# A change to a kernel

A Trainium2 kernel in raw Bass. Each change is traced through the code before it is run; then its result is given, and at the end why.

## The inputs

From the reference program:

~~~python
kernel_name = 'mk_gnn_preln_d2_gnn_r32_82bd08'
~~~

The reference program's inputs, by name, type and shape:

~~~text
x: float32 [50000, 128]
src: int32 [50000]
dst: int32 [50000]
edge_attr_64: float32 [50000, 64]
edge_weight: float32 [50000]
node_vec: float32 [50000]
L0_gnn_W0: float32 [128, 128]
L0_gnn_b0: float32 [128]
L0_gnn_W1: float32 [128, 128]
L0_gnn_b1: float32 [128]
L0_gnn_W2: float32 [128, 128]
L0_gnn_b2: float32 [128]
L0_gnn_g0: float32 [128]
L0_gnn_be0: float32 [128]
L0_gnn_g1: float32 [128]
L0_gnn_be1: float32 [128]
L1_gnn_Wt: float32 [1, 64]
L1_gnn_bt: float32 [64]
L1_gnn_Wq1: float32 [128, 128]
L1_gnn_bq1: float32 [128]
L1_gnn_Wk1: float32 [128, 128]
L1_gnn_bk1: float32 [128]
L1_gnn_Wv1: float32 [128, 128]
L1_gnn_bv1: float32 [128]
L1_gnn_We1: float32 [128, 128]
L1_gnn_Wskip1: float32 [128, 128]
L1_gnn_bskip1: float32 [128]
L1_gnn_Wq2: float32 [128, 128]
L1_gnn_bq2: float32 [128]
L1_gnn_Wk2: float32 [128, 128]
L1_gnn_bk2: float32 [128]
L1_gnn_Wv2: float32 [128, 128]
L1_gnn_bv2: float32 [128]
L1_gnn_We2: float32 [128, 128]
L1_gnn_Wskip2: float32 [128, 128]
L1_gnn_bskip2: float32 [128]
~~~

## The kernel

This version passes the check below. Parts that the changes do not touch are left out, as marked.

~~~python
import math
from contextlib import ExitStack
import concourse.bass as bass
from concourse import mybir
F32 = mybir.dt.float32
I32 = mybir.dt.int32
U32 = mybir.dt.uint32
ALU = mybir.AluOpType
ACT = mybir.ActivationFunctionType
AX = mybir.AxisListType
P = 128
NJ = 8
EG = 7
HALF = NJ // 2
BANK = 512
HEADS = 4
EPS = 1e-5
W0COLS = 132
BIG = 1.0e38
NO_NODE = 65536
MAGIC = 1.5 * 2.0 ** 23
TWO_PI_HI = 6.28125
TWO_PI_LO = 2.0 * math.pi - TWO_PI_HI
class Steps:
    def __init__(self, sem, per_group):
        self.sem, self.per_group = sem, per_group
    def start(self, g):
        self.g, self.k = g, 0
    def mark(self, ins):
        ins.then_inc(self.sem, 1)
        self.k += 1
    def wait(self, eng):
        eng.wait_ge(self.sem, self.g * self.per_group + self.k)
    def end(self):
        assert self.k == self.per_group, (self.k, self.per_group)
class State:
    pass
def fresh_semaphores(nc, st, names, primed=None, gpsimd_dma=()):
    assert len(names) <= len(st.pool)
    nc.gpsimd.sem_clear(range(st.pool[0].num, st.pool[-1].num + 1))
    sems = dict(zip(names, st.pool))
    for name, credit in (primed or {}).items():
        nc.gpsimd.sem_inc(sems[name], credit)
    nc.all_engine_barrier()
    for name in gpsimd_dma:
        sems[name] = st.ctx.enter_context(nc.semaphore(f"{name}_{st.phase}"))
    return sems
def setup_phase(nc, st, a):
    N, E, EC, NR = st.N, st.E, st.EC, st.NR
# ... lines 50 to 52 left out
    with ExitStack() as ctx:
        sb = lambda n, sh, d=F32: ctx.enter_context(nc.sbuf_tensor(n, sh, d))
# ... lines 55 to 62 left out
        block = ctx.enter_context(nc.Block())
        n_w = 0
        @block.gpsimd
        def _(pool):
            nc.gpsimd.memset(zeros[:, :], 0.0).then_inc(s["fill"], 1)
            nc.gpsimd.memset(st.src_i[:, :], 0).then_inc(s["fill"], 1)
            nc.gpsimd.memset(dst_i[:, :], NO_NODE).then_inc(s["fill"], 1)
            nc.gpsimd.memset(next_i[:, :], NO_NODE + 1).then_inc(s["fill"], 1)
            nc.gpsimd.memset(st.ew[:, :], 0.0).then_inc(s["fill"], 1)
            nc.gpsimd.memset(st.nv[:, :], 0.0).then_inc(s["fill"], 1)
            nc.gpsimd.memset(st.ident[:, :], 0.0).then_inc(s["fill"], 1)
            nc.gpsimd.memset(st.tri[:, :], 1.0).then_inc(s["fill"], 1)
            nc.gpsimd.memset(st.ones[:, :], 1.0).then_inc(s["fill"], 1)
            nc.gpsimd.memset(st.eps[:, :], EPS).then_inc(s["fill"], 1)
            nc.gpsimd.memset(st.half_pi[:, :], math.pi / 2).then_inc(s["fill"], 1)
            pool.wait_ge(s["fill"], 11)
            nc.gpsimd.affine_select(out=st.ident[:, :], in_=st.ident[:, :], compare_op=ALU.not_equal, fill=1.0,
                                    base=0, pattern=[[-1, P]], channel_multiplier=1).then_inc(s["tri"], 1)
            nc.gpsimd.affine_select(out=st.tri[:, :], in_=st.tri[:, :], compare_op=ALU.is_gt, fill=0.0,
                                    base=0, pattern=[[1, P]], channel_multiplier=-1).then_inc(s["tri"], 1)
        @block.sync
        def _(sp):
            nonlocal n_w
            plain = [(st.w[0], a["L0_gnn_W0"]), (st.w[1], a["L0_gnn_W1"]), (st.w[2], a["L0_gnn_W2"])]
            for c in range(2):
                for j, name in enumerate(("Wk", "Wv", "Wq", "Wskip")):
                    plain.append((st.w4[:, c, j * P:(j + 1) * P], a[f"L1_gnn_{name}{c + 1}"]))
                    bias = a[f"L1_gnn_b{name[1:]}{c + 1}"]
                    plain.append((st.b4[:, c, j * P:(j + 1) * P],
                                  bias.rearrange("(o n) -> o n", o=1).broadcast_to([P, P])))
                plain.append((st.we[:, c * P:(c + 1) * P], a[f"L1_gnn_We{c + 1}"]))
            for layer in range(3):
                plain.append((st.b0[:, layer, :],
                              a[f"L0_gnn_b{layer}"].rearrange("(o n) -> o n", o=1).broadcast_to([P, P])))
            for j, name in enumerate(("g0", "be0", "g1", "be1")):
                plain.append((st.gb[:, j:j + 1], a[f"L0_gnn_{name}"].rearrange("(n o) -> n o", o=1)))
            TD = st.TD
            plain.append((st.wt[:, :], a["L1_gnn_Wt"].broadcast_to([P, TD])))
            plain.append((st.bt[:, :], a["L1_gnn_bt"].rearrange("(o n) -> o n", o=1).broadcast_to([P, TD])))
            for dst, src in plain:
                sp.dma_start(dst if isinstance(dst, bass.AP) else dst[:, :], src).then_inc(s["load"], 16)
            n_w = len(plain)
            sp.wait_ge(s["fill"], 11)
            edge_lists = [(st.src_i, a["src"]), (dst_i, a["dst"]), (st.ew, a["edge_weight"])]
            for tile, flat in edge_lists:
                sp.dma_start(tile[0:full, :],
                             flat[0:full * EC].rearrange("(p t) -> p t", t=EC)).then_inc(s["load2"], 16)
                sp.dma_start(tile[full:full + 1, 0:rest],
                             flat[full * EC:E].rearrange("(o t) -> o t", o=1)).then_inc(s["load2"], 16)
            with nc.allow_non_contiguous_dma(reason="one element per partition"):
                sp.dma_start(next_i[0:full, :],
                             a["dst"][EC:EC + (full - 1) * EC + 1:EC].rearrange("(p o) -> p o", o=1)
                             ).then_inc(s["load2"], 16)
            G, tail = st.NGROUPS - 1, st.TAILP
            nvv = st.nv[:, :].rearrange("p (g j) -> p g j", j=NJ)
            sp.dma_start(nvv[:, 0:G, :],
                         a["node_vec"][0:G * P * NJ].rearrange("(g p j) -> p g j", p=P, j=NJ)
                         ).then_inc(s["load2"], 16)
            sp.dma_start(nvv[0:tail, G, :],
                         a["node_vec"][G * P * NJ:N].rearrange("(p j) -> p j", j=NJ)).then_inc(s["load2"], 16)
            sp.wait_ge(s["load"], 16 * n_w)
            sp.wait_ge(s["load2"], 16 * 9)
        @block.scalar
        def _(act):
            act.dma_start(st.msg[0:E, :].rearrange("(p r) d -> p (r d)", p=16),
                          a["edge_attr_64"].rearrange("(p r) d -> p (r d)", p=16),
                          max_dma_last_dim=32768).then_inc(s["msgpad"], 16)
            act.wait_ge(s["fill"], 11)
            pad = (P * EC - E) * st.MD // 16
            act.dma_start(st.msg[E:P * EC, :].rearrange("(p r) d -> p (r d)", p=16),
                          zeros[0:16, 0:pad]).then_inc(s["msgpad"], 16)
            n = 0
            for table, width in ((st.agg0, W0COLS), (st.agg, P)):
                view = table.rearrange("(p r) d -> p (r d)", p=P)
                piece = EC * width // 8
                for k in range(8):
                    act.dma_start(view[:, k * piece:(k + 1) * piece], zeros[:, 0:piece]).then_inc(s["zero"], 16)
                    n += 1
            act.wait_ge(s["zero"], 16 * n)
            act.wait_ge(s["msgpad"], 32)
        @block.vector
        def _(dve):
            chain = Steps(s["step"], 99)
            chain.start(0)
            def link(ins):
                chain.mark(ins)
                chain.wait(dve)
            dve.wait_ge(s["load2"], 16 * 9)
            link(nc.vector.tensor_copy(st.dstf[:, :], dst_i[:, :]))
            link(nc.vector.tensor_copy(nextf[:, :], next_i[:, :]))
            link(nc.vector.memset(st.cont[:, 0:1], 0.0))
            link(nc.vector.tensor_tensor(st.cont[:, 1:EC], st.dstf[:, 1:EC], st.dstf[:, 0:EC - 1], ALU.is_equal))
            link(nc.vector.memset(st.contn[:, EC - 1:EC], 0.0))
            link(nc.vector.tensor_scalar(st.contn[:, 0:EC - 1], st.cont[:, 1:EC], 1.0, None, ALU.mult))
            link(nc.vector.tensor_tensor(lastf[:, 0:EC - 1], st.dstf[:, 0:EC - 1], st.dstf[:, 1:EC], ALU.not_equal))
            link(nc.vector.tensor_tensor(lastf[:, EC - 1:EC], st.dstf[:, EC - 1:EC], nextf[:, :], ALU.not_equal))
            link(nc.vector.tensor_scalar(tmp[:, :], lastf[:, :], -float(NO_NODE), float(NO_NODE),
                                         ALU.mult, ALU.add))
            link(nc.vector.tensor_tensor(tmp[:, :], tmp[:, :], st.dstf[:, :], ALU.add))
            link(nc.vector.tensor_copy(st.sidx_i[:, :], tmp[:, :]))
            link(nc.vector.tensor_scalar(tmp[:, :], st.dstf[:, :], float(N - 1), None, ALU.min))
            link(nc.vector.tensor_copy(st.qidx_i[:, :], tmp[:, :]))
            link(nc.vector.tensor_scalar(st.pen[:, :], st.cont[:, :], BIG, -BIG, ALU.mult, ALU.add))
            link(nc.vector.tensor_scalar(st.penn[:, :], st.contn[:, :], BIG, -BIG, ALU.mult, ALU.add))
            first, last = st.dstf[:, 0:1], st.dstf[:, EC - 1:EC]
            link(nc.vector.tensor_scalar(st.in_first[:, :], st.dstf[:, :], first, None, ALU.is_equal))
            link(nc.vector.tensor_scalar(st.in_last[:, :], st.dstf[:, :], last, None, ALU.is_equal))
            link(nc.vector.tensor_tensor(ends[:, 0:1], first, last, ALU.not_equal))
            link(nc.vector.tensor_scalar(st.two_ended[:, :], ends[:, 0:1], 1.0, None, ALU.mult))
            link(nc.vector.tensor_tensor(ends[:, 1:2], ends[:, 0:1], lastf[:, EC - 1:EC], ALU.max))
            link(nc.vector.tensor_scalar(ends[:, 2:3], ends[:, 1:2], -float(NO_NODE), float(NO_NODE),
                                         ALU.mult, ALU.add))
            link(nc.vector.tensor_tensor(ends[:, 3:4], ends[:, 2:3], first, ALU.add))
            link(nc.vector.tensor_copy(st.carry_to[:, :], ends[:, 3:4]))
            link(nc.vector.tensor_copy(st.carry_from[:, :], first))
            dve.wait_ge(s["tri"], 2)
            link(nc.vector.tensor_scalar(diag[:, 0, :], st.ident[:, :], first, None, ALU.mult))
            chain.mark(nc.vector.tensor_scalar(diag[:, 1, :], st.ident[:, :], last, None, ALU.mult))
            dve.sem_inc(s["diag2"], 1)
            chain.wait(dve)
            nc.vector.memset(ends[:, 0:1], 0.0).then_inc(s["diag"], 1)
            dve.wait_ge(s["bc"], 1)
            for m, (row, col) in enumerate(((0, first), (1, first), (0, last), (1, last))):
                link(nc.vector.tensor_scalar(st.same[:, m, :], st.psA[:, 0, row * P:(row + 1) * P], col, None,
                                             ALU.is_equal))
            link(nc.vector.tensor_tensor(st.carry[:, :], st.same[:, 2, :], st.tri[:, :], ALU.mult))
            link(nc.vector.tensor_scalar(st.pen_same[:, :, :], st.same[:, :, :], BIG, -BIG, ALU.mult, ALU.add))
        @block.tensor
        def _(pe):
            pe.wait_ge(s["diag"], 1)
            nc.tensor.matmul(st.psA[:, 0, 0:P], st.ones[:, :], diag[:, 0, :], start=True, stop=True)
            nc.tensor.matmul(st.psA[:, 0, P:2 * P], st.ones[:, :], diag[:, 1, :],
                             start=True, stop=True).then_inc(s["bc"], 1)
def pipelined(eng, groups, stages, hi=None):
    deepest = max(lag for _, lag in stages)
    lo = -(-deepest // 2)
    hi = groups // 2 if hi is None else hi
    def step(k):
        for body, lag in stages:
            if 0 <= k - lag < groups:
                body(k - lag, (k - lag) % 2, (k - lag) // 2)
    for k in range(2 * lo):
        step(k)
    with eng.Fori(lo, hi) as pair:
        for c in range(2):
            for body, lag in stages:
                d = (c - lag) // 2
                body(2 * pair + (c - lag), (c - lag) % 2, pair + d if d else pair)
    for k in range(2 * hi, groups + deepest):
        step(k)
def node_phase(nc, st, kind, agg=None, add=None, resid=None, bias=None, w=None, wide=None, affine=None,
               stores=(), final=None, first_table=False):
    N, NR, G = st.N, st.NR, st.NGROUPS - 1
    norm = kind in ("first", "deg", "sage")
    sage = kind in ("deg", "sage")
    has_z = kind != "first"
    nload = (agg is not None) + (add is not None) + (resid is not None)
    wide_n = wide is not None
    units = NJ if wide_n else NJ // HALF
    ocols = BANK if wide_n else (W0COLS if first_table else P)
    names = ["loaded0", "loaded1", "z_ready", "step", "stats", "std", "normed", "tposed", "h_ready", "y_done",
             "y_out", "nv_put", "stored0", "stored1", "z_out", "z_stored0", "z_stored1", "ones",
             "fence", "o_free", "z_free", "taken", "step_b"]
    nst = len(stores)
    primed = dict(z_ready=2, normed=2 * NJ, tposed=2 * NJ, h_ready=4, y_done=2 * units, y_out=4,
                  o_free=2, z_free=2, taken=2)
    s = fresh_semaphores(nc, st, names, primed)
    loaded = (s["loaded0"], s["loaded1"])
    stored = (s["stored0"], s["stored1"])
    z_stored = (s["z_stored0"], s["z_stored1"])
    acols = W0COLS if kind == "deg" else P
    ycols = W0COLS if kind == "deg" else P
    grouped = lambda t: t.rearrange("(g p j) d -> p g j d", p=P, j=NJ)
    with ExitStack() as ctx:
        sb = lambda n, sh, d=F32: ctx.enter_context(nc.sbuf_tensor(f"{n}_{st.phase}", sh, d))
        A = sb("A", [P, 2, NJ, acols]) if agg is not None else None
        Y = sb("Y", [P, 2, NJ, ycols]) if add is not None else None
        X = sb("X", [P, 2, NJ, P]) if resid is not None else None
        Z = sb("Z", [P, 2, NJ, P]) if has_z else X
        S = sb("S", [P, 2, NJ, P]) if sage else Z
        nrm = sb("nrm", [P, 2, NJ, P]) if norm else Z
        bn = sb("bn", [P, 2, NJ, 6])
        mv = sb("mv", [P, 2, NJ, 2])
        std = sb("std", [P, 2, NJ])
        rstd = sb("rstd", [P, 2, NJ])
        deg1 = sb("deg1", [P, 2, NJ])
        inv = sb("inv", [P, 2, NJ])
        hT = sb("hT", [P, 2, NJ * P]) if kind != "final" else None
        O = sb("O", [P, 2, NJ, ocols]) if kind != "final" else None
        psA, psB = st.psA, st.psB
        block = ctx.enter_context(nc.Block())
        def load(sp, g, slot, tail):
            for tile, table in ((A, agg), (Y, add), (X, resid)):
                if tile is None:
                    continue
                if table.shape[0] == N and tail:
                    src = table[G * P * NJ:N, :].rearrange("(p j) d -> p j d", j=NJ)
                    sp.dma_start(tile[0:st.TAILP, slot, :, :], src).then_inc(loaded[slot], 16)
                else:
                    src = grouped(table[0:G * P * NJ, :]) if table.shape[0] == N else grouped(table)
                    sp.dma_start(tile[:, slot:slot + 1, :, :].rearrange("p g j d -> p g (j d)"),
                                 src[:, bass.ds(g, 1), :, :].rearrange("p g j d -> p g (j d)")
                                 ).then_inc(loaded[slot], 16)
        def consumed(sp, g):
            if norm:
                sp.wait_ge(s["normed"], g * NJ + NJ + 2 * NJ)
            elif kind == "final":
                sp.wait_ge(s["z_out"], g + 1)
            else:
                sp.wait_ge(s["z_ready"], g + 3)
        @block.sync
        def _(sp):
            def z_out(g, slot, i):
                sp.wait_ge(s["z_out"], g + 1)
                if final.shape[0] == N and isinstance(g, int) and g == G:
                    sp.dma_start(final[G * P * NJ:N, :].rearrange("(p j) d -> p j d", j=NJ),
                                 Z[0:st.TAILP, slot, :, :]).then_inc(z_stored[slot], 16)
                else:
                    dst = grouped(final[0:G * P * NJ, :]) if final.shape[0] == N else grouped(final)
                    sp.dma_start(dst[:, bass.ds(g, 1), :, :].rearrange("p g j d -> p g (j d)"),
                                 Z[:, slot:slot + 1, :, :].rearrange("p g j d -> p g (j d)")
                                 ).then_inc(z_stored[slot], 16)
            def z_retire(g, slot, i):
                sp.wait_ge(z_stored[slot], 16 * (i + 1))
                sp.sem_inc(s["z_free"], 1)
            def load_next(g, slot, i):
                if isinstance(g, int) and g + 2 > G:
                    return
                consumed(sp, g)
                load(sp, g + 2, slot, isinstance(g, int) and g + 2 == G)
            def y_out(g, slot, i):
                sp.wait_ge(s["y_out"], (g + 1) * units + 4)
                if first_table:
                    sp.wait_ge(s["nv_put"], g + 1)
                for table, lo, hi in stores:
                    sp.dma_start(grouped(table)[:, bass.ds(g, 1), :, :].rearrange("p g j d -> p (g j) d"),
                                 O[:, slot, :, lo:hi]).then_inc(stored[slot], 16)
            def y_retire(g, slot, i):
                sp.wait_ge(stored[slot], 16 * nst * (i + 1))
                sp.sem_inc(s["o_free"], 1)
            load(sp, 0, 0, False)
            load(sp, 1, 1, False)
            stages = [(z_out, 0), (z_retire, 1)] if final is not None else []
            stages.append((load_next, 0))
            if nst:
                stages += [(y_out, 2), (y_retire, 3)]
            pipelined(sp, G + 1, stages, hi=(G - 2) // 2)
        if has_z:
            @block.gpsimd
            def _(pool):
                def body(g, slot, i):
                    pool.wait_ge(loaded[slot], 16 * nload * (i + 1))
                    if sage:
                        pool.wait_ge(s["taken"], g + 1)
                    elif kind == "conv":
                        pool.wait_ge(s["tposed"], g * NJ + NJ)
                    else:
                        pool.wait_ge(s["z_free"], g + 1)
                    nc.gpsimd.tensor_tensor(S[:, slot, :, :], A[:, slot, :, 0:P], Y[:, slot, :, 0:P],
                                            ALU.add).then_inc(s["z_ready"], 1)
                pipelined(pool, G + 1, [(body, 0)])
        @block.vector
        def _(dve):
            if first_table:
                for slot in range(2):
                    nc.vector.memset(O[:, slot, :, P + 1:W0COLS], 1.0).then_inc(s["ones"], 1)
                dve.wait_ge(s["ones"], 2)
            chain = Steps(s["step"], (3 if kind == "deg" else 0) + (1 if sage else 0)
                          + (2 * NJ - 1 if norm else 0))
            chain_b = Steps(s["step_b"], 1)
            bcast = lambda ap: ap.unsqueeze(2).broadcast_to([P, NJ, P])
            def statistics(g, slot, i):
                chain.start(g)
                z = Z[:, slot, :, :]
                if has_z:
                    dve.wait_ge(s["z_ready"], g + 3)
                if kind in ("first", "deg", "final"):
                    dve.wait_ge(loaded[slot], 16 * nload * (i + 1))
                if kind == "deg":
                    chain.mark(nc.vector.tensor_scalar(deg1[:, slot, :], A[:, slot, :, P + 1], 1.0, None, ALU.add))
                    chain.wait(dve)
                    chain.mark(nc.vector.reciprocal(inv[:, slot, :], deg1[:, slot, :]))
                    chain.wait(dve)
                    chain.mark(nc.vector.tensor_scalar(st.inv[:, bass.ds(g * NJ, NJ)], inv[:, slot, :], 1.0, None,
                                                       ALU.mult))
                    chain.wait(dve)
                if sage:
                    if final is not None:
                        dve.wait_ge(s["z_free"], g + 1)
                    nc.vector.tensor_tensor(z, S[:, slot, :, :], bcast(st.inv[:, bass.ds(g * NJ, NJ)]),
                                            ALU.mult).then_inc(s["taken"], 1)
                    dve.wait_ge(s["taken"], g + 3)
                    chain.mark(nc.vector.tensor_tensor(
                        z, z, st.b0[:, bias, :].unsqueeze(1).broadcast_to([P, NJ, P]), ALU.add))
                    chain.wait(dve)
                if resid is not None and kind != "first":
                    dve.wait_ge(loaded[slot], 16 * nload * (i + 1))
                    nc.vector.tensor_tensor(z, z, X[:, slot, :, :], ALU.add).then_inc(s["z_out"], 1)
                    dve.wait_ge(s["z_out"], g + 1)
                if norm:
                    for j in range(NJ):
                        chain.mark(nc.vector.bn_stats(bn[:, slot, j, :], Z[:, slot, j, :]))
                    chain.wait(dve)
                    dve.sem_inc(s["fence"], 1)
                    for j in range(NJ):
                        ins = nc.vector.bn_aggr(mv[:, slot, j, :], bn[:, slot, j, :])
                        if j < NJ - 1:
                            chain.mark(ins)
                    ins.then_inc(s["stats"], 1)
                    chain.wait(dve)
                chain.end()
            def normalise(g, slot, i):
                chain_b.start(g)
                dve.wait_ge(s["std"], g + 1)
                chain_b.mark(nc.vector.reciprocal(rstd[:, slot, :], std[:, slot, :]))
                chain_b.wait(dve)
                dve.wait_ge(s["tposed"], g * NJ + NJ)
                for j in range(NJ):
                    nc.vector.tensor_scalar(nrm[:, slot, j, :], Z[:, slot, j, :], mv[:, slot, j, 0:1],
                                            rstd[:, slot, j:j + 1], ALU.subtract,
                                            ALU.mult).then_inc(s["normed"], 1)
            def products_out(g, slot, i):
                dve.wait_ge(s["o_free"], g + 1)
                for u in range(units):
                    dve.wait_ge(s["y_done"], g * units + u + 1 + 2 * units)
                    nc.vector.tensor_tensor(O[:, slot, u, :], psB[:, u % 4, :], st.b4[:, wide, :],
                                            ALU.add).then_inc(s["y_out"], 1)
            def node_vec_out(g, slot, i):
                dve.wait_ge(s["o_free"], g + 1)
                nc.vector.tensor_scalar(O[:, slot, :, P], st.nv[:, bass.ds(g * NJ, NJ)], 1.0, None,
                                        ALU.mult).then_inc(s["nv_put"], 1)
            stages = [(statistics, 0)] if norm or kind == "final" else []
            if norm:
                stages.append((normalise, 1))
            if first_table:
                stages.append((node_vec_out, 2))
            if wide_n:
                stages.append((products_out, 2 if norm else 0))
            pipelined(dve, G + 1, stages)
        if kind == "final":
            return
        @block.scalar
        def _(act):
            def deviation(g, slot, i):
                act.wait_ge(s["stats"], g + 1)
                act.activation(std[:, slot, :], mv[:, slot, :, 1], ACT.Sqrt,
                               bias=st.eps[:, 0:1]).then_inc(s["std"], 1)
            def features(g, slot, i):
                for half in range(2):
                    act.wait_ge(s["tposed"], g * NJ + (half + 1) * HALF + 2 * NJ)
                    act.wait_ge(s["y_done"], g * units + units)
                    out = hT[:, slot, half * BANK:(half + 1) * BANK]
                    src = psA[:, 2 * slot + half, :]
                    if kind == "conv":
                        ins = act.activation(out, src, ACT.Copy)
                    elif affine is None:
                        ins = act.activation(out, src, ACT.Relu)
                    else:
                        ins = act.activation(out, src, ACT.Relu, scale=st.gb[:, affine:affine + 1],
                                             bias=st.gb[:, affine + 1:affine + 2])
                    ins.then_inc(s["h_ready"], 1)
            def products_out(g, slot, i):
                act.wait_ge(s["o_free"], g + 1)
                for u in range(units):
                    act.wait_ge(s["y_done"], g * units + u + 1 + 2 * units)
                    act.activation(O[:, slot, HALF * u:HALF * (u + 1), 0:P],
                                   psB[:, 2 * slot + u, :].rearrange("p (j d) -> p j d", d=P),
                                   ACT.Copy).then_inc(s["y_out"], 1)
            stages = [(deviation, 0), (features, 1)] if norm else [(features, 0)]
            if not wide_n:
                stages.append((products_out, 2))
            pipelined(act, G + 1, stages)
        @block.tensor
        def _(pe):
            def transposes(g, slot, i):
                if norm:
                    pe.wait_ge(s["normed"], g * NJ + NJ + 2 * NJ)
                else:
                    pe.wait_ge(s["z_ready"], g + 3)
                pe.wait_ge(s["h_ready"], g * 2 + 2)
                for j in range(NJ):
                    nc.tensor.transpose(psA[:, 2 * slot + j // HALF, (j % HALF) * P:(j % HALF + 1) * P],
                                        nrm[:, slot, j, :], st.ident[:, :]).then_inc(s["tposed"], 1)
            def products(g, slot, i):
                for u in range(units):
                    if u % (units // 2) == 0:
                        pe.wait_ge(s["h_ready"], g * 2 + u // (units // 2) + 1 + 4)
                    pe.wait_ge(s["y_out"], g * units + u + 1)
                    if wide_n:
                        ins = nc.tensor.matmul(psB[:, u % 4, :], hT[:, slot, u * P:(u + 1) * P],
                                               st.w4[:, wide, :], start=True, stop=True)
                    else:
                        for j in range(HALF):
                            t = u * HALF + j
                            ins = nc.tensor.matmul(psB[:, 2 * slot + u, j * P:(j + 1) * P],
                                                   hT[:, slot, t * P:(t + 1) * P], st.w[w][:, :],
                                                   start=True, stop=True)
                    ins.then_inc(s["y_done"], 1)
            pipelined(pe, G + 1, [(transposes, 0), (products, 1)])
def edge_groups(eng, total, body):
    with eng.Fori(0, total // 2) as i:
        for slot in range(2):
            body(2 * i + slot, slot, i)
def segment_sum_phase(nc, st, table, cols, agg, embed=False, take_rel=False, weighted=None):
    EC, NG = st.EC, st.EC // EG
    TD, MD = st.TD, st.MD
    names = ["idx_copied", "sidx_copied", "fence", "summed", "rel", "start",
             "msg0", "msg1", "step", "ang", "tenc", "tposed", "eat", "e_done", "e_out", "e_st0", "e_st1",
             "v0", "v1", "weighted", "tail",
             "sums_free", "eb_free"]
    primed = dict(summed=2 * EG, sums_free=2, rel=2, weighted=2, tenc=2, ang=2, tposed=2 * EG,
                  eat=4, e_done=8, e_out=4, eb_free=2)
    s = fresh_semaphores(nc, st, names, primed, gpsimd_dma=("rows0", "rows1", "scat0", "scat1"))
    rows_in, scat = (s["rows0"], s["rows1"]), (s["scat0"], s["scat1"])
    msg_in, e_st, v_in = (s["msg0"], s["msg1"]), (s["e_st0"], s["e_st1"]), (s["v0"], s["v1"])
    with ExitStack() as ctx:
        sb = lambda n, sh, d=F32: ctx.enter_context(nc.sbuf_tensor(f"{n}_{st.phase}", sh, d))
# ... lines 480 to 483 left out
        V = sb("V", [P, 2, EG, P]) if weighted else None
        if embed:
            EA = sb("EA", [P, 2, EG, TD + MD])
# ... lines 487 to 489 left out
            EB = sb("EB", [P, 2, EG, 2 * P])
        psA, psB = st.psA, st.psB
        block = ctx.enter_context(nc.Block())
        @block.gpsimd
        def _(pool):
            def gathers(g, slot):
                pool.wait_ge(s["summed"], EG * g + EG)
                if take_rel:
                    pool.wait_ge(s["rel"], g + 1)
                pool.sem_inc(s["fence"], 1)
                nc.gpsimd.tensor_copy(gidx[:, slot, :], st.src_i[:, bass.ds(g * EG, EG)]
                                      ).then_inc(s["idx_copied"], 1)
                pool.wait_ge(s["idx_copied"], g + 1)
                pool.sem_inc(s["fence"], 1)
                for j in range(EG):
                    nc.gpsimd.indirect_dma_start(rows[:, slot, j, :], None, table[:, :],
                                                 bass.IndirectOffsetOnAxis(gidx[:, slot, j:j + 1], 0)
                                                 ).then_inc(rows_in[slot], 16)
            def retire(slot, i):
                pool.wait_ge(scat[slot], 16 * EG * (i + 1))
                pool.sem_inc(s["sums_free"], 1)
            def scatters(g, slot, midway=None):
                nc.gpsimd.tensor_copy(sidx[:, slot, :], st.sidx_i[:, bass.ds(g * EG, EG)]
                                      ).then_inc(s["sidx_copied"], 1)
                pool.wait_ge(s["sidx_copied"], g + 1)
                pool.wait_ge(s["summed"], EG * g + EG + 2 * EG)
                pool.sem_inc(s["fence"], 1)
                for j in range(EG):
                    if j == 3 and midway is not None:
                        retire(*midway)
                    nc.gpsimd.indirect_dma_start(agg[:, :], bass.IndirectOffsetOnAxis(sidx[:, slot, j:j + 1], 0),
                                                 sums[:, slot, j, :], None, bounds_check=st.NR - 1,
                                                 oob_is_err=False).then_inc(scat[slot], 16)
            if weighted:
                scatters(0, 0)
                with pool.Fori(0, NG // 2 - 1) as i:
                    scatters(2 * i + 1, 1, midway=(0, i))
                    scatters(2 * i + 2, 0, midway=(1, i))
                scatters(NG - 1, 1, midway=(0, NG // 2 - 1))
            else:
                gathers(0, 0)
                gathers(1, 1)
                scatters(0, 0)
                with pool.Fori(0, NG // 2 - 1) as i:
                    gathers(2 * i + 2, 0)
                    retire(0, i)
                    scatters(2 * i + 1, 1)
                    gathers(2 * i + 3, 1)
                    retire(1, i)
                    scatters(2 * i + 2, 0)
                retire(0, NG // 2 - 1)
                scatters(NG - 1, 1)
            retire(1, NG // 2 - 1)
        @block.vector
        def _(dve):
            nc.vector.memset(sums[:, 1, EG - 1, :], 0.0).then_inc(s["start"], 1)
            dve.wait_ge(s["start"], 1)
            chain = Steps(s["step"], 6)
            def body(g, slot, i):
                if weighted:
                    dve.wait_ge(v_in[slot], 16 * (i + 1))
                    att = st.alpha[:, :, bass.ds(g * EG, EG)].rearrange("p h t -> p t h")
                    nc.vector.tensor_tensor(rows[:, slot, :, :].rearrange("p t (h c) -> p t h c", h=HEADS),
                                            V[:, slot, :, :].rearrange("p t (h c) -> p t h c", h=HEADS),
                                            att.unsqueeze(3).broadcast_to([P, EG, HEADS, P // HEADS]),
                                            ALU.mult).then_inc(s["weighted"], 1)
                    dve.wait_ge(s["weighted"], g + 3)
                else:
                    dve.wait_ge(rows_in[slot], 16 * EG * (i + 1))
                dve.wait_ge(s["sums_free"], g + 1)
                for j in range(EG):
                    before = sums[:, slot, j - 1, :] if j else sums[:, 1 - slot, EG - 1, :]
                    dve.wait_ge(s["summed"], EG * g + j + 2 * EG)
                    nc.vector.scalar_tensor_tensor(
                        sums[:, slot, j, :], before, st.cont[:, bass.ds(g * EG + j, 1)], rows[:, slot, j, :],
                        ALU.mult, ALU.add).then_inc(s["summed"], 1)
                if take_rel:
                    nc.vector.tensor_tensor(st.rel[:, bass.ds(g * EG, EG)], rows[:, slot, :, P],
                                            st.ew[:, bass.ds(g * EG, EG)], ALU.subtract).then_inc(s["rel"], 1)
                if embed:
                    chain.start(g)
                    a = ang[:, slot, :, :]
                    dve.wait_ge(s["tenc"], g + 1)
                    chain.mark(nc.vector.tensor_tensor(
                        a, st.rel[:, bass.ds(g * EG, EG)].unsqueeze(2).broadcast_to([P, EG, TD]),
                        st.wt[:, :].unsqueeze(1).broadcast_to([P, EG, TD]), ALU.mult))
                    chain.wait(dve)
                    chain.mark(nc.vector.tensor_tensor(
                        a, a, st.bt[:, :].unsqueeze(1).broadcast_to([P, EG, TD]), ALU.add))
                    chain.wait(dve)
                    chain.mark(nc.vector.tensor_scalar(turn[:, :, :], a, 1.0 / (2 * math.pi), MAGIC,
                                                       ALU.mult, ALU.add))
                    chain.wait(dve)
                    chain.mark(nc.vector.tensor_scalar(turn[:, :, :], turn[:, :, :], MAGIC, None, ALU.subtract))
                    chain.wait(dve)
                    chain.mark(nc.vector.scalar_tensor_tensor(a, turn[:, :, :], -TWO_PI_HI, a, ALU.mult, ALU.add))
                    chain.wait(dve)
                    chain.mark(nc.vector.scalar_tensor_tensor(a, turn[:, :, :], -TWO_PI_LO, a, ALU.mult, ALU.add))
                    chain.wait(dve)
                    nc.vector.scalar_tensor_tensor(a, a, -1.0, a, ALU.mult, ALU.max).then_inc(s["ang"], 1)
                    chain.end()
            edge_groups(dve, NG, body)
            dve.wait_ge(s["summed"], EG * NG + 2 * EG)
            nc.vector.tensor_copy(st.tail[:, 0:cols], sums[:, 1, EG - 1, :]).then_inc(s["tail"], 1)
        if weighted:
            @block.sync
            def _(sp):
                def body(g, slot, i):
                    sp.wait_ge(s["weighted"], g + 1)
                    sp.dma_start(V[:, slot, :, :],
                                 st.vj[:, bass.ds(g * EG, EG), :]).then_inc(v_in[slot], 16)
                edge_groups(sp, NG, body)
        if not embed:
            return
        @block.sync
        def _(sp):
            def load(g, slot):
                sp.dma_start(EA[:, slot, :, TD:TD + MD],
                             st.msg.rearrange("(p t) d -> p t d", p=P)[:, bass.ds(g * EG, EG), :]
                             ).then_inc(msg_in[slot], 16)
            def store(g, slot):
                sp.wait_ge(s["e_out"], 4 * g + 4 + 4)
                for c in range(2):
                    sp.dma_start(st.e[c][:, bass.ds(g * EG, EG), :],
                                 EB[:, slot, :, c * P:(c + 1) * P]).then_inc(e_st[slot], 16)
            def load_next_then_store(g, slot):
                sp.wait_ge(s["tposed"], EG * g + EG + 2 * EG)
                load(g + 2, slot)
                store(g, slot)
            def retire(slot, i):
                sp.wait_ge(e_st[slot], 32 * (i + 1))
                sp.sem_inc(s["eb_free"], 1)
            load(0, 0)
            load(1, 1)
            load_next_then_store(0, 0)
            with sp.Fori(0, NG // 2 - 2) as i:
                load_next_then_store(2 * i + 1, 1)
                retire(0, i)
                load_next_then_store(2 * i + 2, 0)
                retire(1, i)
            load_next_then_store(NG - 3, 1)
            retire(0, NG // 2 - 2)
            store(NG - 2, 0)
            retire(1, NG // 2 - 2)
            store(NG - 1, 1)
            retire(0, NG // 2 - 1)
            retire(1, NG // 2 - 1)
        @block.scalar
        def _(act):
            def body(g, slot, i):
                act.wait_ge(s["ang"], g + 3)
                act.wait_ge(s["tposed"], EG * g + EG)
                act.activation(EA[:, slot, :, 0:TD], ang[:, slot, :, :], ACT.Sin, scale=-1.0,
                               bias=st.half_pi[:, 0:1]).then_inc(s["tenc"], 1)
                for half in range(2):
                    n = (4 if half == 0 else EG - 4) * P
                    act.wait_ge(s["tposed"], EG * g + (4 if half == 0 else EG) + 2 * EG)
                    act.wait_ge(s["e_done"], 4 * g + 4)
                    act.activation(eaT[:, slot, half * BANK:half * BANK + n], psA[:, 2 * slot + half, 0:n],
                                   ACT.Copy).then_inc(s["eat"], 1)
                for b in range(4):
                    n = min(2, EG - 2 * b)
                    act.wait_ge(s["e_done"], 4 * g + b + 1 + 8)
                    act.wait_ge(s["eb_free"], g + 1)
                    act.activation(EB[:, slot, 2 * b:2 * b + n, :],
                                   psB[:, b, 0:n * 2 * P].rearrange("p (t d) -> p t d", d=2 * P),
                                   ACT.Copy).then_inc(s["e_out"], 1)
            edge_groups(act, NG, body)
        @block.tensor
        def _(pe):
            def body(g, slot, i):
                pe.wait_ge(s["tenc"], g + 3)
                pe.wait_ge(msg_in[slot], 16 * (i + 1))
                pe.wait_ge(s["eat"], 2 * g + 2)
                for j in range(EG):
                    nc.tensor.transpose(psA[:, 2 * slot + j // 4, (j % 4) * P:(j % 4 + 1) * P],
                                        EA[:, slot, j, :], st.ident[:, :]).then_inc(s["tposed"], 1)
                for b in range(4):
                    if b in (0, 2):
                        pe.wait_ge(s["eat"], 2 * g + b // 2 + 1 + 4)
                    pe.wait_ge(s["e_out"], 4 * g + b + 1)
                    for j in range(2 * b, min(2 * b + 2, EG)):
                        ins = nc.tensor.matmul(psB[:, b, (j % 2) * 2 * P:(j % 2 + 1) * 2 * P],
                                               eaT[:, slot, j * P:(j + 1) * P], st.we[:, :],
                                               start=True, stop=True)
                    ins.then_inc(s["e_done"], 1)
            edge_groups(pe, NG, body)
def carry_phase(nc, st, agg, cols):
    s = fresh_semaphores(nc, st, ["c", "sum"], gpsimd_dma=("got", "put"))
    with ExitStack() as ctx:
        row = ctx.enter_context(nc.sbuf_tensor(f"row_{st.phase}", [P, cols], F32))
        block = ctx.enter_context(nc.Block())
        @block.tensor
        def _(pe):
            nc.tensor.matmul(st.psA[:, 0, 0:cols], st.carry[:, :], st.tail[:, 0:cols],
                             start=True, stop=True).then_inc(s["c"], 1)
        @block.gpsimd
        def _(pool):
            nc.gpsimd.indirect_dma_start(row[:, :], None, agg[:, :],
                                         bass.IndirectOffsetOnAxis(st.carry_from[:, 0:1], 0)
                                         ).then_inc(s["got"], 16)
            pool.wait_ge(s["sum"], 1)
            nc.gpsimd.indirect_dma_start(agg[:, :], bass.IndirectOffsetOnAxis(st.carry_to[:, 0:1], 0),
                                         row[:, :], None, bounds_check=st.NR - 1,
                                         oob_is_err=False).then_inc(s["put"], 16)
            pool.wait_ge(s["put"], 16)
        @block.vector
        def _(dve):
            dve.wait_ge(s["c"], 1)
            dve.wait_ge(s["got"], 16)
            nc.vector.tensor_tensor(row[:, :], row[:, :], st.psA[:, 0, 0:cols], ALU.add).then_inc(s["sum"], 1)
def score_phase(nc, st, conv):
    EC, NG = st.EC, st.EC // EG
    names = ["idx_copied", "fence", "scored", "v_ready", "step", "e0", "e1", "v_st0", "v_st1", "v_free"]
    s = fresh_semaphores(nc, st, names, dict(scored=2, v_ready=2, v_free=2),
                         gpsimd_dma=("got0", "got1"))
    got, e_in, v_st = (s["got0"], s["got1"]), (s["e0"], s["e1"]), (s["v_st0"], s["v_st1"])
    scale = 1.0 / math.sqrt(P // HEADS)
    with ExitStack() as ctx:
        sb = lambda n, sh, d=F32: ctx.enter_context(nc.sbuf_tensor(f"{n}_{st.phase}", sh, d))
        idx = sb("idx", [P, 2, 2, EG], I32)
        KV = sb("KV", [P, 2, EG, 2 * P])
        Q = sb("Q", [P, 2, EG, P])
        Eb = sb("Eb", [P, 2, EG, P])
        V = sb("V", [P, 2, EG, P])
        dots = sb("dots", [P, 2, EG * HEADS])
        block = ctx.enter_context(nc.Block())
        @block.gpsimd
        def _(pool):
            def body(g, slot, i):
                pool.wait_ge(s["scored"], g + 1)
                pool.sem_inc(s["fence"], 1)
                for side, index in ((0, st.src_i), (1, st.qidx_i)):
                    nc.gpsimd.tensor_copy(idx[:, slot, side, :], index[:, bass.ds(g * EG, EG)]
                                          ).then_inc(s["idx_copied"], 1)
                pool.wait_ge(s["idx_copied"], 2 * g + 2)
                pool.sem_inc(s["fence"], 1)
                for j in range(EG):
                    nc.gpsimd.indirect_dma_start(KV[:, slot, j, :], None, st.kv[:, :],
                                                 bass.IndirectOffsetOnAxis(idx[:, slot, 0, j:j + 1], 0)
                                                 ).then_inc(got[slot], 16)
                    nc.gpsimd.indirect_dma_start(Q[:, slot, j, :], None, st.q[:, :],
                                                 bass.IndirectOffsetOnAxis(idx[:, slot, 1, j:j + 1], 0)
                                                 ).then_inc(got[slot], 16)
            edge_groups(pool, NG, body)
        @block.sync
        def _(sp):
            def load(g, slot):
                sp.dma_start(Eb[:, slot, :, :], st.e[conv][:, bass.ds(g * EG, EG), :]).then_inc(e_in[slot], 16)
            def store(g, slot):
                sp.wait_ge(s["v_ready"], g + 3)
                sp.dma_start(st.vj[:, bass.ds(g * EG, EG), :], V[:, slot, :, :]).then_inc(v_st[slot], 16)
            def store_then_load(g, slot):
                store(g, slot)
                sp.wait_ge(s["scored"], g + 3)
                load(g + 2, slot)
            def retire(slot, i):
                sp.wait_ge(v_st[slot], 16 * (i + 1))
                sp.sem_inc(s["v_free"], 1)
            load(0, 0)
            load(1, 1)
            store_then_load(0, 0)
            with sp.Fori(0, NG // 2 - 2) as i:
                store_then_load(2 * i + 1, 1)
                retire(0, i)
                store_then_load(2 * i + 2, 0)
                retire(1, i)
            store_then_load(NG - 3, 1)
            retire(0, NG // 2 - 2)
            store(NG - 2, 0)
            retire(1, NG // 2 - 2)
            store(NG - 1, 1)
            retire(0, NG // 2 - 1)
            retire(1, NG // 2 - 1)
        @block.vector
        def _(dve):
            chain = Steps(s["step"], 3)
            def body(g, slot, i):
                chain.start(g)
                dve.wait_ge(got[slot], 32 * EG * (i + 1))
                dve.wait_ge(e_in[slot], 16 * (i + 1))
                dve.wait_ge(s["v_free"], g + 1)
                nc.vector.tensor_tensor(V[:, slot, :, :], KV[:, slot, :, P:2 * P], Eb[:, slot, :, :],
                                        ALU.add).then_inc(s["v_ready"], 1)
                k = KV[:, slot, :, 0:P]
                chain.mark(nc.vector.tensor_tensor(k, k, Eb[:, slot, :, :], ALU.add))
                chain.wait(dve)
                chain.mark(nc.vector.tensor_tensor(Q[:, slot, :, :], k, Q[:, slot, :, :], ALU.mult))
                chain.wait(dve)
                chain.mark(nc.vector.tensor_reduce(
                    dots[:, slot, :], Q[:, slot, :, :].rearrange("p t (h c) -> p (t h) c", h=HEADS),
                    AX.X, ALU.add))
                chain.wait(dve)
                nc.vector.tensor_scalar(st.alpha[:, :, bass.ds(g * EG, EG)].rearrange("p h t -> p t h"),
                                        dots[:, slot, :].rearrange("p (t h) -> p t h", h=HEADS), scale, None,
                                        ALU.mult).then_inc(s["scored"], 1)
                chain.end()
            edge_groups(dve, NG, body)
def softmax_phase(nc, st):
    EC = st.EC
    s = fresh_semaphores(nc, st, ["step", "d", "m", "e", "x", "t", "u"])
    H = HEADS
    with ExitStack() as ctx:
        sb = lambda n, sh, d=F32: ctx.enter_context(nc.sbuf_tensor(f"{n}_{st.phase}", sh, d))
# ... lines 794 to 802 left out
        block = ctx.enter_context(nc.Block())
        inside = (st.in_first, st.in_last)
        @block.vector
        def _(dve):
            chain = Steps(s["step"], 999)
            chain.start(0)
            def link(ins):
                chain.mark(ins)
                chain.wait(dve)
            for side in range(2):
# ... lines 813 to 868 left out
        def _(act):
            act.wait_ge(s["x"], 1)
            act.activation(st.alpha[:, :, :], st.alpha[:, :, :], ACT.Exp).then_inc(s["e"], 1)
        @block.tensor
        def _(pe):
            pe.wait_ge(s["d"], 1)
            for side in range(2):
                for h in range(H):
                    ins = nc.tensor.matmul(st.psA[:, side, h * P:(h + 1) * P], st.ones[:, :],
                                           diag[:, side * H + h, :], start=True, stop=True)
            ins.then_inc(s["m"], 1)
            pe.wait_ge(s["t"], 1)
            for side in range(2):
                for other in range(2):
                    mask = st.same[:, 2 * other + side, :]
                    ins = nc.tensor.matmul(st.psB[:, 0, side * H:(side + 1) * H], mask,
                                           part[:, other * H:(other + 1) * H],
                                           start=(other == 0), stop=(other == 1))
            ins.then_inc(s["u"], 1)
def build(nc, a, out):
    st = State()
# ... lines 890 to 900 left out
    EC, NR, N = st.EC, st.NR, st.N
    dram = lambda n, sh: nc.dram_tensor(n, sh, F32, kind="Internal").ap()
# ... lines 903 to 911 left out
    with ExitStack() as ctx:
        sb = lambda n, sh, d=F32: ctx.enter_context(nc.sbuf_tensor(n, sh, d))
# ... lines 914 to 932 left out
        st.psA = ctx.enter_context(nc.psum_tensor("psA", [P, 4, BANK], F32))
        st.psB = ctx.enter_context(nc.psum_tensor("psB", [P, 4, BANK], F32))
        st.pool = [ctx.enter_context(nc.semaphore(f"phase_sem{i}")) for i in range(28)]
        st.phase, st.ctx = 0, ctx
        def run(fn, *args, **kw):
            fn(nc, st, *args, **kw)
            nc.all_engine_barrier()
            st.phase += 1
        run(setup_phase, a)
        run(node_phase, "first", resid=a["x"], w=0, stores=[(table0, 0, W0COLS)], first_table=True)
        run(segment_sum_phase, table0, W0COLS, st.agg0, take_rel=True)
        run(carry_phase, st.agg0, W0COLS)
        run(node_phase, "deg", agg=st.agg0, add=table0, bias=0, w=1, affine=0, stores=[(table1, 0, P)])
        run(segment_sum_phase, table1, P, st.agg, embed=True)
        run(carry_phase, st.agg, P)
        run(node_phase, "sage", agg=st.agg, add=table1, bias=1, w=2, affine=2, stores=[(table2, 0, P)])
        run(segment_sum_phase, table2, P, st.agg)
        run(carry_phase, st.agg, P)
        tables = lambda skip: [(st.kv, 0, 2 * P), (st.q, 2 * P, 3 * P), (skip, 3 * P, 4 * P)]
        run(node_phase, "sage", agg=st.agg, add=table2, resid=a["x"], bias=2, wide=0, stores=tables(st.skip),
            final=x1)
        for conv in range(2):
            run(score_phase, conv)
            run(softmax_phase)
            run(segment_sum_phase, None, P, st.agg, weighted=True)
            run(carry_phase, st.agg, P)
            if conv == 0:
                run(node_phase, "conv", agg=st.agg, add=st.skip, wide=1, stores=tables(skip2))
        run(node_phase, "final", agg=st.agg, add=skip2, resid=x1, final=out)
_INS = ["x", "src", "dst", "edge_attr_64", "edge_weight", "node_vec",
        "L0_gnn_W0", "L0_gnn_b0", "L0_gnn_W1", "L0_gnn_b1", "L0_gnn_W2", "L0_gnn_b2",
# ... lines 964 to 967 left out
def kernel(**inputs):
# ... lines 969 to 974 left out
    for name in _INS:
        arr = _np.ascontiguousarray(inputs[name])
        arrays[f"in_{name}"] = arr
        args[name] = nc.dram_tensor(f"in_{name}", arr.shape, _mybir.dt.from_np(arr.dtype), kind="ExternalInput").ap()
    out = nc.dram_tensor("out_0", inputs["x"].shape, F32, kind="ExternalOutput").ap()
# ... lines 980 to 983 left out
~~~

## The check

Each version is built for the chip and then run in the instruction-level simulator with its race detector on. The run must end, and the outputs must be finite and agree with the reference within bounds. A version can fail by a data race, a semaphore race, a deadlock, NaN or inf, wrong values, a read of memory that it has not written, or a refusal by the build. The simulator fills memory that was never written with NaN and refuses most reads of bytes that still belong to an earlier tile. The race detector takes semaphore waits and drains, with what follows from them, as order. Queue order serves between TensorE's matmuls and transposes, except in the row-tile case below; on another engine it does not order a compute instruction's write after an earlier compute instruction's read, whatever the distance. It also counts as data races, when nothing orders them, two engines on one PSUM bank and 32-partition quadrant, reads included; two matmuls from different row tiles of one tiling mode into one bank and quadrant; and two Pool instructions in which different Q7 cores both read or both write the same 16 partitions, the cores being counted from each operand's start partition. A wait on an engine's compute instruction covers its earlier compute instructions. Most reads of SBUF or PSUM bytes last written under another tensor's name are refused, padding included.

## Change 1, to the kernel above

~~~diff
--- before.py
+++ after.py
@@ -215,7 +215,6 @@
     N, NR, G = st.N, st.NR, st.NGROUPS - 1
     norm = kind in ("first", "deg", "sage")
     sage = kind in ("deg", "sage")
-    has_z = kind != "first"
     nload = (agg is not None) + (add is not None) + (resid is not None)
     wide_n = wide is not None
     units = NJ if wide_n else NJ // HALF
@@ -238,7 +237,7 @@
         A = sb("A", [P, 2, NJ, acols]) if agg is not None else None
         Y = sb("Y", [P, 2, NJ, ycols]) if add is not None else None
         X = sb("X", [P, 2, NJ, P]) if resid is not None else None
-        Z = sb("Z", [P, 2, NJ, P]) if has_z else X
+        Z = sb("Z", [P, 2, NJ, P])
         S = sb("S", [P, 2, NJ, P]) if sage else Z
         nrm = sb("nrm", [P, 2, NJ, P]) if norm else Z
         bn = sb("bn", [P, 2, NJ, 6])
@@ -264,10 +263,10 @@
                                  src[:, bass.ds(g, 1), :, :].rearrange("p g j d -> p g (j d)")
                                  ).then_inc(loaded[slot], 16)
         def consumed(sp, g):
-            if norm:
-                sp.wait_ge(s["normed"], g * NJ + NJ + 2 * NJ)
-            elif kind == "final":
+            if final is not None:
                 sp.wait_ge(s["z_out"], g + 1)
+            elif sage:
+                sp.wait_ge(s["taken"], g + 3)
             else:
                 sp.wait_ge(s["z_ready"], g + 3)
         @block.sync
@@ -307,20 +306,25 @@
             if nst:
                 stages += [(y_out, 2), (y_retire, 3)]
             pipelined(sp, G + 1, stages, hi=(G - 2) // 2)
-        if has_z:
-            @block.gpsimd
-            def _(pool):
-                def body(g, slot, i):
-                    pool.wait_ge(loaded[slot], 16 * nload * (i + 1))
-                    if sage:
-                        pool.wait_ge(s["taken"], g + 1)
-                    elif kind == "conv":
-                        pool.wait_ge(s["tposed"], g * NJ + NJ)
-                    else:
-                        pool.wait_ge(s["z_free"], g + 1)
-                    nc.gpsimd.tensor_tensor(S[:, slot, :, :], A[:, slot, :, 0:P], Y[:, slot, :, 0:P],
-                                            ALU.add).then_inc(s["z_ready"], 1)
-                pipelined(pool, G + 1, [(body, 0)])
+        @block.gpsimd
+        def _(pool):
+            def body(g, slot, i):
+                pool.wait_ge(loaded[slot], 16 * nload * (i + 1))
+                if sage:
+                    pool.wait_ge(s["taken"], g + 1)
+                elif kind == "conv":
+                    pool.wait_ge(s["tposed"], g * NJ + NJ)
+                elif kind == "first":
+                    pool.wait_ge(s["normed"], g * NJ + NJ)
+                else:
+                    pool.wait_ge(s["z_free"], g + 1)
+                if kind == "first":
+                    pool.sem_inc(s["fence"], 1)
+                    ins = nc.gpsimd.tensor_copy(Z[:, slot, :, :], X[:, slot, :, :])
+                else:
+                    ins = nc.gpsimd.tensor_tensor(S[:, slot, :, :], A[:, slot, :, 0:P], Y[:, slot, :, 0:P], ALU.add)
+                ins.then_inc(s["z_ready"], 1)
+            pipelined(pool, G + 1, [(body, 0)])
         @block.vector
         def _(dve):
             if first_table:
@@ -334,9 +338,8 @@
             def statistics(g, slot, i):
                 chain.start(g)
                 z = Z[:, slot, :, :]
-                if has_z:
-                    dve.wait_ge(s["z_ready"], g + 3)
-                if kind in ("first", "deg", "final"):
+                dve.wait_ge(s["z_ready"], g + 3)
+                if kind in ("deg", "final"):
                     dve.wait_ge(loaded[slot], 16 * nload * (i + 1))
                 if kind == "deg":
                     chain.mark(nc.vector.tensor_scalar(deg1[:, slot, :], A[:, slot, :, P + 1], 1.0, None, ALU.add))
@@ -347,6 +350,7 @@
                                                        ALU.mult))
                     chain.wait(dve)
                 if sage:
+                    dve.wait_ge(s["normed"], g * NJ + NJ)
                     if final is not None:
                         dve.wait_ge(s["z_free"], g + 1)
                     nc.vector.tensor_tensor(z, S[:, slot, :, :], bcast(st.inv[:, bass.ds(g * NJ, NJ)]),
~~~

### Trace

1. The hunks in order.
 - `has_z` is removed. Its printed uses were the `Z` allocation, the Pool block guard and the `z_ready` wait in `statistics`.
 - `Z` becomes its own tensor for every kind. Only "first" changes, since there `Z` was `X`.
 - `consumed`, which gates the reload of `A`, `Y`, `X`, now waits on `z_out` if `final` exists, else `taken` if sage, else `z_ready`. The `normed` wait is gone.
 - The Pool block exists for all kinds. "first" waits `normed`, increments `fence`, copies `X` to `Z` and increments `z_ready`.
 - `statistics` always waits `z_ready`. "first" drops its `loaded` wait.
 - For sage kinds `statistics` gains `wait_ge(s["normed"], g * NJ + NJ)` before it writes `z`.

2. Names and space. All three uses of `has_z` are rewritten, so no name is left undefined in `node_phase`. The new `Z` in "first" takes 2·8·128·4 = 8192 bytes per partition. The phase then holds X, Z, nrm and hT at 8 KiB each and O at 2·8·132·4 = 8448. The wide "sage" phase already holds seven 8 KiB tiles and an O of 32 KiB under the same persistent tensors, so "first" is not the largest phase.

3. "first": does Pool read `X` only after it lands? `pool.wait_ge(loaded[slot], 16 * nload * (i + 1))` with nload = 1 gives 16 for g=0 and g=1, 32 for g=2. The next load into a slot is issued only after the previous one is consumed, so two DMAs never share the count in flight. At the tail only `TAILP` partitions are reloaded, yet Pool copies all 128. The other partitions hold the slot's earlier full group, under the name `X`. The old `bn_stats` read the same extent, so no unwritten byte is met.

4. "first": may `X` be overwritten under the copy? `consumed` waits `z_ready` ≥ g+3. Primed with 2, it holds 3 after group 0, 4 after group 1 and g+3 after group g. The increment rides on the copy itself, and no other engine reads `X` in this kind: `bn_stats` and `normalise` read `Z`, and the residual add is excluded by `kind != "first"`. Load g+2 is therefore behind the only reader.

5. "first": may Pool overwrite `Z[slot]` while DVE still reads it?
 - The wait is `normed` ≥ 8g+8, primed 16. For g=0 it needs 8, for g=1 it needs 16, and both are met by priming.
 - For g=2 it needs 24 = 16 + 8, all eight scalings of group 0. For g=5 it needs 48 = 16 + 4·8, groups 0 to 3. In general it is exactly groups 0 to g−2.
 - `bn_stats` of g−2 precedes those scalings on DVE, and was waited on through `chain`. Both readers are covered, and so is the earlier Pool write.
 - `Z` is first read after `dve.wait_ge(s["z_ready"], g + 3)`, which needs the copy of group g. The dropped `loaded` wait protected nothing else.

6. The Pool instruction. `tensor_copy` from SBUF to SBUF in F32 touches no PSUM and is legal on GpSimd. Source and destination start at partition 0 and cover all 128, so each core stays on its own 16. `fence` is now incremented by Pool and DVE, but no line waits on it. It is cleared by the next phase only after `nc.all_engine_barrier()`. No wait can be met by the wrong increment.

7. "deg" and plain "sage": is `taken` late enough for reloading `A` and `Y`? Primed 2, `taken` reaches g+3 when the DVE multiply reading `S` for group g completes. DVE had waited `z_ready` ≥ g+3, so Pool's read of `A` and `Y` is finished. In "deg" DVE also reads `A[:, slot, :, P + 1]`; this instruction is earlier on DVE and its `chain.wait` passes before the multiply. All readers are covered. Only DVE increments `taken` after the priming.

8. Wide "sage" with `final`: `consumed` waits `z_out` ≥ g+1, carried by the residual add, the sole reader of `X`. It follows `taken` and hence `z_ready`, so `A` and `Y` are covered as well. "final" still waits `z_out` and "conv" still waits `z_ready`; both are as before.

9. What else leaned on the removed `normed` wait? Formerly load g+2 implied that the scalings of group g were done, and this reached DVE through `loaded` and `z_ready`. The dependants are tiles DVE rewrites.
 - `Z[slot]` in sage: the multiply of group g overwrites what `normalise(g-2)` read. Queue order on DVE does not cover this. The added wait, 8g+8, is exactly groups 0 to g−2, and it stands before the multiply. The store of `Z` is covered by `z_free` ≥ g+1.
 - `mv[slot]`: `bn_aggr(g)` follows that same wait in sage. In "first" it follows `z_ready`, whose Pool copy waited `normed`. ACT's read of `mv` is behind the `std` wait in `normalise(g-2)`.
 - `bn[slot]`: the last `bn_aggr(g-2)` raises `stats`; ACT waits it and raises `std`, which DVE waited.
 - `rstd[slot]`: the reciprocal of group g comes after `statistics(g)`, hence after the scalings of g−2.
 - `std[slot]`: ACT writes it after `stats` ≥ g+1, behind the completed reciprocal of g−2.
 - `deg1`, `inv`: written before the new wait in "deg", but their readers of g−2 were each followed by `chain.wait`.
 - `S[slot]`: Pool waits `taken` ≥ g+1 = 2 + (g−1), the multiply of g−2.
 - `nrm[slot]`: still behind `tposed`.

10. Can the new waits deadlock? DVE step k runs `statistics(k)`, then `normalise(k-1)`. The wait for groups up to k−2 is served by `normalise(k-2)` in step k−1, already issued. Pool(k) in "first" needs the same, plus load k, issued in SP step k−2 after `z_ready` of k−2. At SP step k, `y_out(k-2)` needs DVE and ACT step k, which need load k, already out; `y_retire(k-3)` needs only stores from the step before. In wide "sage", `z_free` for group k comes from `z_retire(k-2)` in SP step k−1, before `z_out(k)`. No cycle appears, and the `consumed` gates come earlier than before.

11. Loop forms. Pool's `pipelined` has lag 0, so lo = 0, and `g` is symbolic in `Fori`; the `normed` expression has the form already used by PE. The step totals of `chain` are untouched, because the new wait marks nothing. Parts of `build` are left out, but the `node_phase` calls are printed.

12. Weighing. No fault was found. The riskiest new access is the early reload of `A`, `Y` and `X` while `normalise` of the old group may still run, with DVE rewriting `Z[slot]` and `mv[slot]`. It is closed by `dve.wait_ge(s["normed"], g * NJ + NJ)` in sage and Pool's matching wait in "first". Values are unchanged, since `Z` in "first" is an exact copy. The forecast is a pass.

Verdict before the run: it passes the check (chance of passing: 93 in 100).

### Result

The version passed the check.

## Why change 1 passed

A near version failed with a data race:

~~~text
RaceCondition: Single-core race (core 0)
WRITE(Z_7) without proper synchronization with prior op READ(Z_7) which is DVE instruction #4055, but this WRITE is only synchronized with DVE instructions through #4054.
Prior Instruction I-3351 : DVE TensorScalarPtr wait:S[phase_sem7]>=8 out=[dt.float32@nrm_7_set:[[2048, 128], [1, 128]]] in=[dt.float32@Z_7_set:[[2048, 128], [1, 128]], dt.float32@mv_7_set:[[32, 128], [1, 1]], dt.float32@rstd_7_set:[[16, 128], [1, 1]]] op0=AluOpType.subtract reverse0=False op1=AluOpType.mult reverse1=False apply_transpose=False is_tensor_scalar_addr=False is_scalar_tensor_tensor=False is_tensor_tensor_scan=False negate_second_output=False  update:S[phase_sem6]++1
[cut]
~~~

From that version to this one:

~~~diff
--- before.py
+++ after.py
@@ -351,4 +351,5 @@
                     chain.wait(dve)
                 if sage:
+                    dve.wait_ge(s["normed"], g * NJ + NJ)
                     if final is not None:
                         dve.wait_ge(s["z_free"], g + 1)
~~~

The easiest place to break is `Z` in the "sage" kinds. `consumed` used to wait on `normed` before SP reloaded a slot. That reached DVE through `loaded` and `z_ready`, so the multiply of group g was ordered after the scalings of group g−2. Now `consumed` waits on `taken` or `z_out`, which are raised before those scalings. The added `dve.wait_ge(s["normed"], g * NJ + NJ)` restores the order: for g=2 it needs 24 = 16 primed + 8.

The near version lacks only that line. Its message names a write of `Z_7` against a scaling that reads `Z_7` into `nrm_7`. Phase 7 is the plain "sage" call. The attached wait, `phase_sem7` (`tposed`) ≥ 8, marks the first scaling of group 0, so the write is likely the multiply of group 2. "deg" stood earlier, likely because its `chain.wait` after `deg1` already covers the old scalings. "first" is covered by Pool's `normed` wait.

The deciding rule is the checker's stated one: outside TensorE, queue order does not order a compute instruction's write after an earlier compute instruction's read. The printed part of the message names only the reader as a DVE instruction; in the code only DVE writes `Z` in this kind, so the rule is applied to two DVE instructions.

On a chip. No chip run of this version is shown, and a pass in the simulator leaves that open.

The trace in hindsight. The forecast was right. Step 9 decided it: it listed what leaned on the removed `normed` wait and tied `Z[slot]` to the added line, noting that DVE queue order does not cover the overwrite. Recounted, 8g+8 against a priming of 16 is groups 0 to g−2; `taken` ≥ g+3 and `z_ready` ≥ g+3 include group g. The pass settles step 10's doubt about deadlock and step 2's about space, which leaned partly on persistent tensors in left-out lines of `build`. The near version confirms step 9 for the plain "sage" phase; the same omission in the wide "sage" phase is not run.

To carry over. When a reload gate moves from a late semaphore to an earlier one, list every tile that another engine rewrites and whose order came through that gate, per kernel kind. Check that each is still covered by a wait or an explicit drain, same-engine rewrites on DVE included.
